# A change to a kernel

A Trainium2 kernel in Tile. Each change is traced through the code before it is run; then its result is given, and at the end why.

## The inputs

From the reference program:

~~~python
kernel_name = 'mk_perceiver_d4_seqx_r4_52ba4f'
~~~

The reference program's inputs, by name, type and shape:

~~~text
x: float32 [16, 64, 256]
ctx_1024: float32 [16, 1601, 256]
mask_BxSxS2_bk1: bool [16, 64, 1601]
mask_1xSxS2_ff0: float32 [1, 64, 1601]
L0_attn_wq: float32 [256, 64]
L0_attn_bq: float32 [64]
L0_attn_wqc: float32 [64, 128]
L0_attn_bqc: float32 [128]
L0_attn_wqr: float32 [256, 128]
L0_attn_bqr: float32 [128]
L0_attn_wkv: float32 [256, 64]
L0_attn_bkv: float32 [64]
L0_attn_wkr: float32 [256, 128]
L0_attn_bkr: float32 [128]
L0_attn_wkc: float32 [64, 128]
L0_attn_bkc: float32 [128]
L0_attn_wv: float32 [64, 256]
L0_attn_bv: float32 [256]
L0_attn_wo: float32 [256, 256]
L0_attn_bo: float32 [256]
L0_ffn_Wg: float32 [8, 256]
L0_ffn_W1: float32 [8, 682, 256]
L0_ffn_W2: float32 [8, 682, 256]
L0_ffn_W3: float32 [8, 256, 682]
L1_xattn_Wq: float32 [256, 512]
L1_xattn_Wk: float32 [256, 512]
L1_xattn_Wv: float32 [256, 512]
L1_xattn_Wo: float32 [512, 256]
L1_xattn_bo: float32 [256]
L1_attn_w_qkv: float32 [768, 256]
L1_attn_b_qkv: float32 [768]
L1_attn_w_out: float32 [256, 256]
L1_attn_b_out: float32 [256]
L1_ffn_w1: float32 [1024, 256]
L1_ffn_conv_w: float32 [1024, 1, 3]
L1_ffn_conv_b: float32 [1024]
L1_ffn_w2: float32 [256, 1024]
L2_xattn_kernel_q: float32 [1, 1, 256, 256]
L2_xattn_kernel_k: float32 [1, 1, 256, 256]
L2_xattn_kernel_v: float32 [1, 1, 256, 256]
L2_xattn_bias_q: float32 [256]
L2_xattn_bias_k: float32 [256]
L2_xattn_bias_v: float32 [256]
L2_attn_Wq: float32 [256, 256]
L2_attn_Wk: float32 [256, 256]
L2_attn_Wv: float32 [256, 256]
L2_attn_Wfc: float32 [256, 256]
L2_attn_bfc: float32 [256]
L2_attn_gamma: float32 [256]
L2_attn_beta: float32 [256]
L2_ffn_wg_red: float32 [16, 256]
L2_ffn_wg: float32 [8, 16]
L2_ffn_w1: float32 [8, 256, 1024]
L2_ffn_b1: float32 [8, 1024]
L2_ffn_w2: float32 [8, 1024, 256]
L2_ffn_b2: float32 [8, 256]
L3_attn_cpe1_w: float32 [256, 1, 3]
L3_attn_cpe1_b: float32 [256]
L3_attn_norm1_g: float32 [256]
L3_attn_norm1_b: float32 [256]
L3_attn_in_w: float32 [256, 256]
L3_attn_in_b: float32 [256]
L3_attn_actp_w: float32 [256, 256]
L3_attn_actp_b: float32 [256]
L3_attn_dwc_w: float32 [256, 1, 3]
L3_attn_dwc_b: float32 [256]
L3_attn_qk_w: float32 [256, 512]
L3_attn_qk_b: float32 [512]
L3_attn_lepe_w: float32 [256, 1, 3]
L3_attn_lepe_b: float32 [256]
L3_attn_out_w: float32 [256, 256]
L3_attn_out_b: float32 [256]
L3_attn_cpe2_w: float32 [256, 1, 3]
L3_attn_cpe2_b: float32 [256]
L3_attn_norm2_g: float32 [256]
L3_attn_norm2_b: float32 [256]
L3_attn_fc1_w: float32 [256, 1024]
L3_attn_fc1_b: float32 [1024]
L3_attn_fc2_w: float32 [1024, 256]
L3_attn_fc2_b: float32 [256]
L3_ffn_router_w: float32 [8, 256]
L3_ffn_w1: float32 [8, 256, 1024]
L3_ffn_w2: float32 [8, 1024, 256]
~~~

## The kernel

This version passes the check below. Parts that the changes do not touch are left out, as marked.

~~~python
import math
import numpy as np
import concourse.bass as bass
import concourse.tile as tile
from concourse import mybir
F32 = mybir.dt.float32
U8 = mybir.dt.uint8
U32 = mybir.dt.uint32
AF = mybir.ActivationFunctionType
ALU = mybir.AluOpType
AX = mybir.AxisListType
PSUM = bass.MemoryType.PSUM
P = 128
B, S, D = 16, 64, 256
NT = B * S // P
NTOK = B * S
# ... lines 17 to 23 left out
E = 8
CAP = max(1, int(1.25 * NTOK / E * 2))
SPARE = P
HIDP = 768
# ... lines 28 to 33 left out
def _constants():
    p = np.arange(P)
    cols, at = [], {}
    def put(name, a):
        a = np.asarray(a, np.float64).reshape(P, -1)
        n = sum(c.shape[1] for c in cols)
        at[name] = (n, a.shape[1])
        cols.append(a)
    same = (p[:, None] // S) == (p[None, :] // S)
# ... lines 43 to 51 left out
    put("spare", NTOK + p[:, None])
# ... lines 53 to 70 left out
    return np.ascontiguousarray(np.concatenate(cols, 1).astype(np.float32)), at
# ... lines 72 to 86 left out
def _layout(inp):
# ... lines 88 to 92 left out
    out = {
        "x": np.ascontiguousarray(a["x"].reshape(NTOK, D)),
# ... lines 95 to 119 left out
    def rows(*mats):
        parts = [m.reshape(E, -1, P, m.shape[2]).transpose(0, 2, 1, 3).reshape(E * P, -1) for m in mats]
# ... lines 122 to 126 left out
    out["L0_experts"] = rows(
# ... lines 128 to 130 left out
    out["L2_experts"] = rows(a["L2_ffn_w1"], a["L2_ffn_w2"], a["L2_ffn_b1"].reshape(E, 8 * P, 1))
    out["L3_experts"] = rows(a["L3_ffn_w1"], a["L3_ffn_w2"])
    pv = []
    for name, n in _PVEC:
# ... lines 135 to 141 left out
        assert v.shape == (P, n), (name, v.shape)
        pv.append(v)
# ... lines 144 to 147 left out
class Net:
# ... lines 149 to 162 left out
    def mm(self, out, lhsT, rhs, start=True, stop=True):
        self.pinned(self.nc.tensor.matmul(out, lhsT, rhs, start=start, stop=stop))
    def tr(self, out, in_):
        n = in_.shape[0]
        self.pinned(self.nc.tensor.transpose(out, in_, self.ident[:n, :n]))
    def psum(self, pool, shape, tag):
        return pool.tile(shape, F32, tag=tag, name=tag)
# ... lines 170 to 177 left out
    def load_constants(self, pool):
# ... lines 179 to 183 left out
        self.cst = pool.tile([P, io["cst"].shape[1]], F32, tag="cst", name="cst")
# ... lines 185 to 209 left out
    def slot(self, pool, tag, parts):
# ... lines 211 to 213 left out
        for src in parts:
            k, n = src.shape
            full, rest = divmod(k, P)
            nch = full + (rest > 0)
# ... lines 218 to 222 left out
            if rest:
                self.nc.sync.dma_start(v[:rest, full, :], src[full * P :, :])
            views.append(v)
# ... lines 226 to 234 left out
    def layernorm(self, small, src, out, eps=1e-5):
# ... lines 236 to 263 left out
    def ready_all(self):
# ... lines 265 to 267 left out
        for h in range(2):
# ... lines 269 to 278 left out
            parts.append((mv, rs))
# ... lines 280 to 323 left out
    def norm_T(self, wk, pp, tag):
        xnT = wk.tile([P, 2, NTOK], F32, tag="xnT", name="xnT")
# ... lines 326 to 337 left out
    def project_T(self, ps, w, xT, cols, tok):
        n = w.shape[1]
        for kc in range(n):
            self.mm(ps, w[:, kc, cols], xT[:, kc, tok], kc == 0, kc == n - 1)
    def project_N(self, ps, xT, t, w, cols=slice(None)):
        n = w.shape[1]
        for kc in range(n):
            self.mm(ps, xT[:, kc, t * P : (t + 1) * P], w[:, kc, cols], kc == 0, kc == n - 1)
    def probs_T(self, sp, pst, Sx, bias, scale, total):
        nc = self.nc
        nc.scalar.activation(Sx, Sx, AF.Exp, bias=bias, scale=scale, accum_out=total)
# ... lines 349 to 360 left out
    def L0_xattn(self, _):
        nc, tc = self.nc, self.tc
        with (
            tc.tile_pool(name="l0x", bufs=1) as wk,
            tc.tile_pool(name="l0xm", bufs=4) as small,
        ):
# ... lines 367 to 373 left out
            ):
# ... lines 375 to 379 left out
                def fetch(b):
                    m8 = sp.tile([P, S2], U8, tag="m8", name="m8", bufs=1)
                    nc.sync.dma_start(m8[0:S], self.io["mask0"][b])
                    nc.sync.dma_start(m8[S:P], self.io["mask0"][b])
                    cn, cT = self.load_ctx(b, "ctx_ones")
                    for kc in range(2):
                        state[2 * b + kc] = dict(b=b, kc=kc, cn=cn, cT=cT, m8=m8, S=[])
# ... lines 387 to 399 left out
                def scores(u, c):
# ... lines 401 to 413 left out
                    st["S"].append(Sx)
# ... lines 415 to 439 left out
                def turn(u, c):
                    st = state[u]
                    Sx = st["S"][c]
                    if c == 3:
                        kn = _key_rows(12)
                        ps = self.psum(pst, [P, 4, P], "pst")
                        for j in range(4):
                            self.tr(ps[:kn, j, :], Sx[:, j, 3 * P : 3 * P + kn])
                        st["tail"] = sp.tile([P, 4, P], F32, tag="PTt", name="PTt")
                        self.pinned(nc.scalar.activation(st["tail"][:kn], ps[:kn], AF.Exp))
                    st["PT"] = []
                    for j in range(4):
                        ps = self.psum(pst, [P, 3, P], "pst")
                        for i in range(3):
                            self.tr(ps[:, i, :], Sx[:, j, i * P : (i + 1) * P])
                        PT = sp.tile([P, 3, P], F32, tag="PT", name="PT", bufs=8)
                        self.pinned(nc.scalar.activation(PT, ps, AF.Exp))
                        st["PT"].append(PT)
# ... lines 458 to 501 left out
                fetch(0)
                prepare(0)
                for n in range(N + 9):
                    if n % 8 == 0 and n // 8 + 1 < B:
                        fetch(n // 8 + 1)
# ... lines 507 to 512 left out
                    if 0 <= n - 5 < N:
                        turn(*divmod(n - 5, 4))
# ... lines 515 to 525 left out
    def L1_xattn(self, w):
        nc, tc = self.nc, self.tc
        Wq, WkT, Wv, Wo = w
        HD, G, LAG = 64, 2, 16
        pin = self.pinned
        with (
            tc.tile_pool(name="l1x", bufs=1) as wk,
            tc.tile_pool(name="l1xm", bufs=4) as small,
        ):
            qT = wk.tile([P, 4, NTOK], F32, tag="qT", name="qT")
# ... lines 536 to 552 left out
            ):
                self.fixed = True
                qk, cT, cn, top, low, acc, Z, ZT = {}, {}, {}, {}, {}, {}, {}, {}
                tiles, oT = {}, {}
# ... lines 557 to 571 left out
                def scores(b, kt):
# ... lines 573 to 579 left out
                    st = tiles[b, kt] = ring.tile([P, 512], F32, tag="st", name="st")
# ... lines 581 to 586 left out
                def turn(b):
                    ps = self.psum(pst, [P, 4, P], "pst")
                    for g in range(4):
                        self.tr(ps[:, g, :], top[b][:, g * P : (g + 1) * P])
                    nm = small.tile([P, 4], F32, tag="nm", name="nm")
                    pin(nc.vector.tensor_reduce(nm, ps, AX.X, ALU.max, negate=True))
                    top[b] = sp.tile([P, 4, P], F32, tag="diag", name="diag", bufs=1)
                    pin(nc.vector.tensor_tensor(
                        top[b], self.ident.unsqueeze(1).to_broadcast([P, 4, P]),
                        nm.unsqueeze(2).to_broadcast([P, 4, P]), ALU.mult,
                    ))
# ... lines 598 to 602 left out
                def lower(b, kt):
                    kn = _key_rows(kt)
                    st = tiles[b, kt][:kn]
                    pin(nc.vector.tensor_tensor(st, st, low[b][:kn], ALU.add))
                    pin(nc.scalar.activation(st, st, AF.Exp, scale=HD**-0.5))
                def values(b, kt):
                    kn = _key_rows(kt)
                    st = tiles.pop((b, kt))
# ... lines 611 to 636 left out
                def heads(b):
                    if b % 2 == 0:
                        oT[b // 2] = sp.tile([P, 4, P], F32, tag="oT", name="oT")
                    po = self.psum(pst, [P, 4, S], "pst")
                    for j in range(4):
                        for c in range(2):
                            for i in range(2):
                                h = 2 * j + i
                                self.mm(
                                    po[i * HD : (i + 1) * HD, j, :],
# ... lines 647 to 649 left out
                    pin(nc.vector.tensor_copy(
                        oT[b // 2][:, :, (b % 2) * S : (b % 2 + 1) * S], po
# ... lines 652 to 658 left out
                def at(t, fn, *args):
                    extra.setdefault(t, []).append((fn, args))
                at(3, self.add_bias, 2)
                for b in range(B):
                    t = NKT * b
                    at(t + NKT, turn, b)
# ... lines 665 to 672 left out
                def fetch(b):
                    (cT[b],) = self.slot(self.stream, "ctxT", (self.io["ctxT"][b],))
# ... lines 675 to 682 left out
                fetch(0)
                for j in range(4):
                    keys(0, j)
                for t in range(NKT * B + LAG + 3):
                    b, kt = divmod(t, NKT)
                    if b + 1 < B and kt == 0:
                        fetch(b + 1)
# ... lines 690 to 704 left out
    def L2_xattn(self, w):
# ... lines 706 to 708 left out
        with (
            tc.tile_pool(name="l2x", bufs=1) as wk,
            tc.tile_pool(name="l2xm", bufs=4) as small,
        ):
            qT = wk.tile([P, 2, NTOK], F32, tag="qT", name="qT")
# ... lines 714 to 725 left out
            with (
# ... lines 727 to 729 left out
                tc.tile_pool(name="l2x_o", bufs=1, space=PSUM) as pso,
            ):
# ... lines 732 to 779 left out
                def outputs(t, two):
                    po = self.psum(pso, [P, D], "pso")
                    for kt in range(NKT):
                        kn = _key_rows(kt)
                        for i, (L, v) in enumerate(two):
                            self.mm(
                                po[i * S : (i + 1) * S, :], L[:kn, kt, :], v[:kn, kt, :],
                                kt == 0, kt == NKT - 1,
                            )
                    nc.vector.scalar_tensor_tensor(
                        self.x[:, t, :], po, 0.0, self.x[:, t, :], ALU.max, ALU.add
# ... lines 791 to 793 left out
                for b in range(B):
# ... lines 795 to 799 left out
                    two.append((logits(b, kT), v))
# ... lines 801 to 804 left out
    def L3_xattn(self, _):
        nc, tc = self.nc, self.tc
        with (
            tc.tile_pool(name="l3x", bufs=1) as wk,
            tc.tile_pool(name="l3xs", bufs=2) as sp,
            tc.tile_pool(name="l3xm", bufs=4) as small,
        ):
            xnT = wk.tile([P, 2, NTOK], F32, tag="xnT", name="xnT")
# ... lines 813 to 902 left out
        py = self.psum(pst, [P, D], "pst")
# ... lines 904 to 918 left out
    def two_values(self, V, t, pp, xT, w, bias):
        n, k = w.shape[1], xT.shape[0]
        bias = bias.rearrange("p (a i f) -> p a i f", i=2, f=16)
        ps = self.psum(pp, [P, 2, 8, 2, 16], "pst")
        for u in range(2):
            for kc in range(n):
                self.mm(
                    ps[:, u].rearrange("p a i f -> p (a i f)"),
                    xT[:, kc, (t + u) * P : (t + u + 1) * P], w[:k, kc, :],
# ... lines 928 to 937 left out
    def L0_attn(self, w):
        nc, tc = self.nc, self.tc
        wq, wkv, wqc, wkc, wqr, wkr, wv, wo = w
        with (
            tc.tile_pool(name="l0a", bufs=1) as wk,
            tc.tile_pool(name="l0am", bufs=4) as small,
            tc.tile_pool(name="l0a_s", bufs=1, space=PSUM) as pss,
        ):
            S4 = self.psum(pss, [P, 4, 2, 2, 2, S], "S4")
            qT = wk.tile([P, 2, NTOK], F32, tag="qT", name="qT")
            k2 = wk.tile([P, 2, 2, NTOK], F32, tag="k2", name="k2")
# ... lines 949 to 953 left out
            ):
# ... lines 955 to 957 left out
                cl = [wn.tile([64, 1, NTOK], F32, tag=f"cl{d}", name="cl") for d in range(2)]
# ... lines 959 to 1021 left out
            ):
# ... lines 1023 to 1048 left out
                def turn(t):
                    Sx = state[t]
                    PT = sp.tile([P, 8, P], F32, tag="PT", name="PT")
                    for g in range(2):
                        ps = self.psum(pst, [P, 4, P], "pst")
                        for i in range(4):
                            self.tr(ps[:, i, :], Sx[:, 4 * g + i, :])
                        self.pinned(nc.scalar.copy(PT[:, 4 * g : 4 * g + 4, :], ps))
                    state[t] = PT
# ... lines 1058 to 1067 left out
                for n in range(NT + 5):
# ... lines 1069 to 1076 left out
                    if 0 <= n - 2 < NT:
                        turn(n - 2)
# ... lines 1079 to 1103 left out
    def elu1_T(self, sp, out, ps, bias, shape):
        nc = self.nc
        e = sp.tile(shape, F32, tag="elu_e", name="elu_e")
# ... lines 1107 to 1113 left out
    def L1_attn(self, w):
# ... lines 1115 to 1117 left out
        with (
            tc.tile_pool(name="l1a", bufs=1) as wk,
            tc.tile_pool(name="l1a_s", bufs=1, space=PSUM) as pss,
        ):
            S4 = self.psum(pss, [P, 4, 2, 2, 2, S], "S4")
            qT = wk.tile([P, 2, NTOK], F32, tag="qT", name="qT")
# ... lines 1124 to 1204 left out
    def L2_attn(self, w):
        nc, tc, pin = self.nc, self.tc, self.pinned
        Wq, Wk, Wv, Wfc = w
        with (
            tc.tile_pool(name="l2a", bufs=1) as wk,
# ... lines 1210 to 1213 left out
            tc.tile_pool(name="l2a_o", bufs=1, space=PSUM) as pso,
        ):
# ... lines 1216 to 1218 left out
            qT = wk.tile([P, 2, NTOK], F32, tag="qT", name="qT")
            kT = wk.tile([P, 2, NTOK], F32, tag="kT", name="kT")
# ... lines 1221 to 1244 left out
            def last(t):
                ps = self.psum(pso, [P, D], "py")
# ... lines 1247 to 1263 left out
            def attend(t):
                rec = small.tile([P, 1], F32, tag="rec", name="rec")
                pin(nc.vector.reciprocal(rec, tot[t]))
                ps = self.psum(pso, [P, D], "av")
# ... lines 1268 to 1282 left out
            def turn(t):
                ps = self.psum(pst, [P, P], "pst")
                self.tr(ps, Sx[t])
                Sx[t] = sp.tile([P, P], F32, tag="PT", name="PT")
                pin(nc.scalar.copy(Sx[t], ps))
# ... lines 1288 to 1292 left out
            for n in range(NT + 5):
                for lag, fn in (
                    (0, scores), (5, last), (4, back), (3, normal), (2, attend), (1, turn),
                    (0, values),
                ):
                    if 0 <= n - lag < NT:
                        fn(n - lag)
            self.fixed = False
    def first_max(self, small, lg, m, oh):
        nc = self.nc
        shape = [P, NT, E]
        nc.vector.tensor_reduce(m, lg, AX.X, ALU.max)
        nc.vector.tensor_tensor(oh, lg, m.to_broadcast(shape), ALU.is_equal)
        nc.vector.scalar_tensor_tensor(
            oh, oh, -float(E), self.c("iota8").unsqueeze(1).to_broadcast(shape), ALU.mult, ALU.add
        )
        lo = small.tile([P, NT, 1], F32, tag="first", name="first", bufs=2)
        nc.vector.tensor_reduce(lo, oh, AX.X, ALU.min)
        nc.vector.tensor_tensor(oh, oh, lo.to_broadcast(shape), ALU.is_equal)
    def top2(self, small, lg):
        nc = self.nc
        oh = small.tile([P, 2 * NT, E], F32, tag="oh", name="oh")
        gate = small.tile([P, 2 * NT], F32, tag="gate", name="gate")
        m = small.tile([P, 2, NT, 1], F32, tag="m", name="m")
        self.first_max(small, lg, m[:, 0], oh[:, :NT, :])
        lg2 = small.tile([P, NT, E], F32, tag="lg2", name="lg2")
        nc.vector.scalar_tensor_tensor(lg2, oh[:, :NT, :], -BIG, lg, ALU.mult, ALU.add)
        self.first_max(small, lg2, m[:, 1], oh[:, NT:, :])
        e2 = small.tile([P, NT], F32, tag="e2", name="e2")
        nc.vector.tensor_tensor(e2, m[:, 1, :, 0], m[:, 0, :, 0], ALU.subtract)
        nc.scalar.activation(e2, e2, AF.Exp)
        g1, g2 = gate[:, :NT], gate[:, NT:]
        nc.vector.tensor_scalar(g1, e2, 1.0, None, ALU.add)
        nc.vector.reciprocal(g1, g1)
        nc.vector.tensor_tensor(g2, e2, g1, ALU.mult)
        return oh, gate
    def places(self, small, pp, oh, K):
        nc = self.nc
        G, pad = K * NT, 8
        flat = oh.rearrange("p g e -> p (g e)")
        ps = self.psum(pp, [P, G, E], "pst")
        self.mm(ps.rearrange("p g e -> p (g e)"), self.c("ones"), flat)
        within = self.psum(pp, [P, G, E], "pst")
        self.mm(within.rearrange("p g e -> p (g e)"), self.c("tri"), flat)
        cum = [small.tile([P, pad + G, E], F32, tag=f"cum{i}", name="cum") for i in range(2)]
        for c in cum:
            nc.vector.memset(c[:, :pad, :], 0.0)
        nc.vector.tensor_copy(cum[0][:, pad:, :], ps)
        step = 1
        while step < G:
            nc.vector.tensor_tensor(
                cum[1][:, pad:, :], cum[0][:, pad:, :], cum[0][:, pad - step : pad - step + G, :],
                ALU.add,
            )
            cum.reverse()
            step *= 2
        place = small.tile([P, G, E], F32, tag="place", name="place")
        nc.vector.tensor_tensor(place, within, cum[0][:, pad - 1 : pad - 1 + G, :], ALU.add)
        return place, cum[0][:, pad + NT - 1, :], cum[0][:, pad + G - 1, :]
    def slots(self, small, pp, oh, gate, place, count, K, tiles):
        nc = self.nc
        G = K * NT
        full = small.tile([P, E, 8], F32, tag="full", name="full")
        nc.vector.tensor_tensor(
            full, count.unsqueeze(2).to_broadcast([P, E, 8]),
            self.c("steps").unsqueeze(1).to_broadcast([P, E, 8]), ALU.is_gt,
        )
        num = small.tile([P, E], F32, tag="num", name="num")
        nc.vector.tensor_reduce(num, full, AX.X, ALU.add)
        before = full
        nc.vector.tensor_tensor(
            before, num.unsqueeze(1).to_broadcast([P, E, E]),
            self.c("below").rearrange("p (a b) -> p a b", b=E), ALU.mult,
        )
        base = small.tile([P, E], F32, tag="base", name="base")
        nc.vector.tensor_reduce(base, before, AX.X, ALU.add)
        end = small.tile([P, E], F32, tag="end", name="end")
        nc.vector.tensor_tensor(end, base, num, ALU.add)
        past = small.tile([P, tiles, E], F32, tag="past", name="past")
        nc.vector.tensor_tensor(
            past, self.c("iota24")[:, :tiles].unsqueeze(2).to_broadcast([P, tiles, E]),
            end.unsqueeze(1).to_broadcast([P, tiles, E]), ALU.is_ge,
        )
        who = small.tile([P, tiles], F32, tag="who", name="who")
# ... lines 1377 to 1382 stand in the diff
        lo = small.tile([P, G], F32, tag="slot", name="slot")
        nc.vector.tensor_reduce(lo, place, AX.X, ALU.add)
        hi = small.tile([P, G], F32, tag="hi", name="hi")
        nc.vector.tensor_scalar(hi, lo, 1.0 / P, -63.5 / P, ALU.mult, ALU.add)
        nc.vector.tensor_scalar(hi, hi, MAGIC, MAGIC, ALU.add, ALU.subtract)
        nc.vector.scalar_tensor_tensor(lo, hi, -float(P), lo, ALU.mult, ALU.add)
        V = small.tile([P, 3, G, tiles], F32, tag="V", name="V")
        shape = [P, G, tiles]
        nc.vector.tensor_tensor(
            V[:, 2], self.c("iota24")[:, :tiles].unsqueeze(1).to_broadcast(shape),
            hi.unsqueeze(2).to_broadcast(shape), ALU.is_equal,
        )
        nc.gpsimd.tensor_tensor(V[:, 1], V[:, 2], gate.unsqueeze(2).to_broadcast(shape), ALU.mult)
        for k in range(K):
            g = slice(k * NT, (k + 1) * NT)
            nc.vector.tensor_tensor(
                V[:, 0, g], V[:, 2, g], self.c("tok").unsqueeze(2).to_broadcast([P, NT, tiles]),
                ALU.mult,
            )
        ps = self.psum(pp, [P, 3, tiles], "pst")
        for g in range(0, G, 4):
            R = small.tile([P, 4, P], F32, tag="R", name="R", bufs=2)
            nc.vector.tensor_tensor(
                R, self.c("iota128").unsqueeze(1).to_broadcast([P, 4, P]),
                lo[:, g : g + 4].unsqueeze(2).to_broadcast([P, 4, P]), ALU.is_equal,
            )
            for i in range(4):
                self.mm(ps, R[:, i, :], V[:, :, g + i, :], g + i == 0, g + i == G - 1)
        spare = self.c("spare")
        none = small.tile([P, tiles], F32, tag="none", name="none")
        nc.vector.tensor_scalar(none, ps[:, 2, :], -1.0, 1.0, ALU.mult, ALU.add)
        nc.vector.tensor_scalar(none, none, spare, None, ALU.mult)
        token = small.tile([P, tiles], U32, tag="token", name="token")
# ... lines 1416 to 1425 stand in the diff
        def fetch(i, rows):
            W = wp.tile([P, width], F32, tag="W", name="W", bufs=3)
            r = nc.values_load(
                rows[0:1, i : i + 1], [mybir.EngineType.SP], min_val=0, max_val=(E - 1) * P
            )
            for o in (slice(0, cols), slice(cols, width)):
                nc.sync.dma_start(W[:, o], self.io[weights][bass.ds(r, P), o])
            return W
        def gather(i):
            xs = sp.tile([P, D], F32, tag="xs", name="xs", bufs=3)
            nc.gpsimd.indirect_dma_start(
                xs, None, xin, bass.IndirectOffsetOnAxis(token[:, i : i + 1], 0),
                bounds_check=NTOK + SPARE - 1,
            )
            return xs
        def turn(xs):
            ps = self.psum(pst, [P, 2, P], "pst")
            for kc in range(2):
                self.tr(ps[:, kc, :], xs[:, kc * P : (kc + 1) * P])
            xT = sp.tile([P, 2, P], F32, tag="xT", name="xT")
            self.evac(xT, ps)
            return xT
        self.fixed = True
        W, xs = {0: fetch(0, rows)}, [gather(0), gather(1)]
# ... lines 1450 to 1463 stand in the diff
            for c in range(n):
                self.mm(po, hT[:, c, :], W2[:, c, :], c == 0, c == n - 1)
            y = sp.tile([P, D], F32, tag="y", name="y")
            nc.vector.tensor_scalar(y, po, share[:, i : i + 1], None, ALU.mult)
            nc.gpsimd.indirect_dma_start(
# ... lines 1469 to 1474 stand in the diff
                self.x[:, t : t + 2, :],
                total[t * P : (t + 2) * P, :].rearrange("(t p) d -> p t d", p=P),
            )
        if name != "l3":
            self.ready_all()
    def gate_logits(self, name, small, pst):
        nc, pin = self.nc, self.pinned
        xin = self.dram.tile([NTOK + SPARE, D], F32, tag=f"{name}i", name=f"{name}i")
        nc.sync.dma_start(
            xin[NTOK:, :].rearrange("p (a d) -> p a d", d=64),
            self.zero.unsqueeze(1).to_broadcast([P, D // 64, 64]),
        )
        lg = small.tile([P, NT, E], F32, tag="lg", name="lg")
        self.fixed = True
        if name == "l2":
            sq = small.tile([E, 16], F32, tag="sq", name="sq")
            nc.vector.tensor_tensor(sq, self.wg2, self.wg2, ALU.mult)
            nr = small.tile([E, 1], F32, tag="nr", name="nr")
            nc.vector.tensor_reduce(nr, sq, AX.X, ALU.add)
            nc.gpsimd.tensor_tensor(nr, nr, self.c("pow")[:E, 1:2], ALU.pow)
            nc.vector.tensor_scalar(nr, nr, 1e-4, None, ALU.max)
            nc.vector.reciprocal(nr, nr)
            wu = small.tile([E, 16], F32, tag="wu", name="wu")
            nc.vector.tensor_scalar(wu, self.wg2, nr, None, ALU.mult)
            ps = self.psum(pst, [P, E], "pst")
            self.tr(ps[:16, :], wu)
            wuT = small.tile([16, E], F32, tag="wuT", name="wuT")
            nc.vector.tensor_copy(wuT, ps[:16, :])
        turned = {}
        def turn(t):
            nc.sync.dma_start(xin[t * P : (t + 1) * P, :], self.xn[:, t, :])
            ps = self.psum(pst, [P, 2, P], "pst")
            for kc in range(2):
                self.tr(ps[:, kc, :], self.xn[:, t, kc * P : (kc + 1) * P])
            turned[t] = small.tile([P, 2, P], F32, tag="gx", name="gx", bufs=2)
            pin(nc.scalar.copy(turned[t], ps))
        def logits(t):
            xT = turned.pop(t)
            ps = self.psum(pst, [P, P], "pst")
            if name == "l2":
                w = self.gates[:, :, 2 * E : 2 * E + 16]
                for kc in range(2):
                    self.mm(ps[:16, :], w[:, kc, :], xT[:, kc, :], kc == 0, kc == 1)
                xr = small.tile([16, P], F32, tag="xr", name="xr", bufs=2)
                pin(nc.vector.tensor_copy(xr, ps[:16, :]))
                turned[t] = xr
                return
            o = 0 if name == "l0" else E
            for kc in range(2):
                self.mm(ps[:, :E], xT[:, kc, :], self.gates[:, kc, o : o + E], kc == 0, kc == 1)
            pin(nc.vector.tensor_copy(lg[:, t, :], ps[:, :E]))
        def reduced(t):
            if name == "l2":
                ps = self.psum(pst, [P, P], "pst")
                self.mm(ps[:, :E], turned.pop(t), wuT)
                pin(nc.vector.tensor_copy(lg[:, t, :], ps[:, :E]))
        for t in range(NT + 2):
            if t < NT:
                turn(t)
            if 0 <= t - 1 < NT:
                logits(t - 1)
            if 0 <= t - 2 < NT:
                reduced(t - 2)
            if t == 3:
                self.normalise()
        self.fixed = False
        return xin, lg
    def two_choices(self, small, pst, oh, gate, cap=None):
        nc = self.nc
        place, one, count = self.places(small, pst, oh, 2)
        if cap is not None:
            own = small.tile([P, 2 * NT, E], F32, tag="own", name="own")
            nc.vector.tensor_copy(own[:, :NT, :], place[:, :NT, :])
            nc.vector.tensor_tensor(
                own[:, NT:, :], place[:, NT:, :], one.unsqueeze(1).to_broadcast([P, NT, E]),
                ALU.subtract,
            )
            nc.vector.scalar_tensor_tensor(own, own, float(cap), oh, ALU.is_le, ALU.mult)
            kept = small.tile([P, 2 * NT], F32, tag="kept", name="kept")
            nc.vector.tensor_reduce(kept, own, AX.X, ALU.add)
            nc.vector.tensor_tensor(gate, gate, kept, ALU.mult)
        return self.slots(small, pst, oh, gate, place, count, 2, 23)
    def L0_ffn(self, _):
        nc, tc = self.nc, self.tc
        with (
            tc.tile_pool(name="l0f", bufs=1) as wk,
# ... lines 1561 to 1565 left out
            tc.tile_pool(name="l0f_o", bufs=2, space=PSUM) as pso,
        ):
            xin, lg = self.gate_logits("l0", small, pst)
            slots = self.two_choices(small, pst, *self.top2(small, lg))
            def hidden(W, xT):
                W1 = W[:, : 2 * HIDP].rearrange("p (c n) -> p c n", n=HIDP)
                W2 = W[:, 2 * HIDP : 4 * HIDP].rearrange("p (c n) -> p c n", n=HIDP)
                hT = sp.tile([P, NC0, P], F32, tag="hT", name="hT")
                for g in range(0, NC0, 3):
                    p1 = self.psum(psh, [P, 3, P], "p1")
                    p2 = self.psum(psh, [P, 3, P], "p2")
                    for w, ps in ((W1, p1), (W2, p2)):
                        for c in range(3):
                            cols = slice((g + c) * P, (g + c + 1) * P)
                            self.project_T(ps[:, c, :], w, xT, cols, slice(None))
                    s = sp.tile([P, 3, P], F32, tag="s", name="s", bufs=1)
                    nc.scalar.activation(s, p1, AF.Silu)
                    nc.vector.tensor_tensor(hT[:, g : g + 3, :], p2, s, ALU.mult)
                return hT
            self.experts(
                "l0", xin, slots, "L0_experts", 4 * HIDP + NC0 * D, 4 * HIDP, 23, wk, sp, pst, pso, hidden
            )
    def L2_ffn(self, _):
        nc, tc = self.nc, self.tc
        shape = [P, NT, E]
        with (
            tc.tile_pool(name="l2f", bufs=1) as wk,
# ... lines 1593 to 1597 left out
            tc.tile_pool(name="l2f_o", bufs=2, space=PSUM) as pso,
        ):
            xin, lg = self.gate_logits("l2", small, pst)
            m = small.tile([P, NT, 1], F32, tag="m", name="m")
            oh = small.tile(shape, F32, tag="oh", name="oh")
            self.first_max(small, lg, m, oh)
            nc.vector.tensor_tensor(lg, lg, m.to_broadcast(shape), ALU.subtract)
# ... lines 1605 to 1608 left out
            place, _one, count = self.places(small, pst, oh, 1)
            slots = self.slots(small, pst, oh, score[:, :, 0], place, count, 1, 15)
            gate = small.tile(shape, F32, tag="gate", name="gate")
            nc.vector.tensor_tensor(gate, oh, score.to_broadcast(shape), ALU.mult)
            gT = small.tile([E, NTOK], F32, tag="gT", name="gT")
# ... lines 1614 to 1622 left out
            self.experts(
                "l2", xin, slots, "L2_experts", 4104, 2048, 15, wk, sp, pst, pso,
                self.gelu_hidden(sp, psh, 4096),
            )
    def gelu_hidden(self, sp, psh, bias=None):
        nc = self.nc
        def hidden(W, xT):
            W1 = W[:, :2048].rearrange("p (c n) -> p c n", n=1024)
            hT = sp.tile([P, 8, P], F32, tag="hT", name="hT")
            for g in range(0, 8, 4):
                ps = self.psum(psh, [P, 4, P], "psh")
                for c in range(4):
                    cols = slice((g + c) * P, (g + c + 1) * P)
                    self.project_T(ps[:, c, :], W1, xT, cols, slice(None))
                if bias is None:
                    nc.scalar.activation(hT[:, g : g + 4, :], ps, AF.Gelu)
                else:
                    for c in range(4):
                        b = W[:, bias + g + c : bias + g + c + 1]
                        nc.scalar.activation(hT[:, g + c, :], ps[:, c, :], AF.Gelu, bias=b)
            return hT
        return hidden
    def L3_ffn(self, _):
        nc, tc = self.nc, self.tc
        with (
            tc.tile_pool(name="l3f", bufs=1) as wk,
# ... lines 1649 to 1653 left out
            tc.tile_pool(name="l3f_o", bufs=2, space=PSUM) as pso,
        ):
            xin, lg = self.gate_logits("l3", small, pst)
            slots = self.two_choices(small, pst, *self.top2(small, lg), cap=CAP)
            self.experts(
                "l3", xin, slots, "L3_experts", 4096, 2048, 23, wk, sp, pst, pso,
# ... lines 1660 to 1664 left out
    def quant_parts(self, pp, w, tag):
# ... lines 1666 to 1669 left out
        def mean():
            ps = self.psum(pp, [P, 1], tag)
            self.mm(ps, self.c("ones"), a[:, 0:1])
            pin(nc.vector.tensor_scalar(m, ps, 1.0 / (P * w.shape[1]), 1e-5, ALU.mult, ALU.max))
# ... lines 1674 to 1694 left out
    def quant_x(self, k):
        nc = self.nc
        self.quant_next = k + 1
        if k < NT:
            self.xscale[k] = self.token_scale(self.xn[:, k, :], "xs")
# ... lines 1700 to 1704 left out
        if 0 <= k - 2 < NT:
            xt = self.xn[:, k - 2, :]
            self.pinned(nc.vector.tensor_scalar(
                xt, xt, MAGIC, self.xscale.pop(k - 2)[:, 0:1], ALU.subtract, ALU.mult
# ... lines 1709 to 1715 left out
    def L1_ffn(self, _):
        nc, tc = self.nc, self.tc
        w1, w2 = self.w1, self.w2
        NH, NU, U = 8, 4, 256
        pin = self.pinned
        cw, cb = self.pv("L1_ffn_conv_w"), self.pv("L1_ffn_conv_b")
        with (
            tc.tile_pool(name="l1f", bufs=2) as wk,
            tc.tile_pool(name="l1fs", bufs=2) as sp,
            tc.tile_pool(name="l1f_p", bufs=3, space=PSUM) as pp,
            tc.tile_pool(name="l1f_n", bufs=1, space=PSUM) as pn,
        ):
# ... lines 1728 to 1731 left out
            xT, hT, conv, nat, sc, hb, po = {}, {}, {}, {}, {}, {}, {}
            def turn_x(u):
# ... lines 1734 to 1740 left out
                xT[u] = wk.tile([P, 2, U], F32, tag="xT", name="xT")
                pin(nc.scalar.copy(xT[u], ps))
            def rows(n, i):
                u, g = divmod(n, 4)
                c = 2 * g + i
                return (
                    hT[u][:, c, :].rearrange("p (b s) -> p b s", s=S),
                    conv[n][:, i, :].rearrange("p (b s) -> p b s", s=S), c,
                )
            def first(n):
                u, g = divmod(n, 4)
                if g == 0:
                    hT[u] = wk.tile([P, NH, U], F32, tag="hT", name="hT", bufs=3)
                ps = conv[n] = self.psum(pp, [P, 2, U], "ps")
                for i in range(2):
                    c = 2 * g + i
                    self.project_T(ps[:, i, :], w1, xT[u], slice(c * P, (c + 1) * P), slice(None))
                for i in range(2):
                    o, p, c = rows(n, i)
# ... lines 1760 to 1762 left out
            def outer(n):
                for i in range(2):
                    o, p, c = rows(n, i)
# ... lines 1766 to 1773 left out
            def gate(n):
                u, g = divmod(n, 4)
                o = hT[u][:, 2 * g : 2 * g + 2, :]
                pin(nc.scalar.activation(o, o, AF.Silu))
            def natural(t):
                u, i = divmod(t, 2)
                nat[t] = self.psum(pn, [P, NH, P], "nat")
                for c in range(NH):
                    self.tr(nat[t][:, c, :], hT[u][:, c, i * P : (i + 1) * P])
# ... lines 1783 to 1798 left out
            def second(t, h):
                if h == 0:
                    po[t] = self.psum(pn, [P, D], "po")
                for c in range(4 * h, 4 * h + 4):
                    self.mm(po[t], hb[t][:, c, :], w2[:, c, :], c == 0, c == NH - 1)
            def into_x(t):
                pin(nc.vector.scalar_tensor_tensor(
                    self.x[:, t, :], po[t], sc[t][:, 0:1], self.x[:, t, :], ALU.mult, ALU.add
# ... lines 1807 to 1855 left out
    def L3_attn(self, w):
# ... lines 1857 to 1859 left out
        NH, NU, U = 8, 4, 256
# ... lines 1861 to 1863 left out
        with (
            tc.tile_pool(name="l3a", bufs=NU) as wk,
            tc.tile_pool(name="l3as", bufs=2) as sp,
            tc.tile_pool(name="l3am", bufs=4) as small,
            tc.tile_pool(name="l3a_p", bufs=8, space=PSUM) as pp,
        ):
# ... lines 1870 to 1881 left out
            def project(w, src, c0=0):
                ps = bank()
                for c in range(2):
                    cols = slice(c0 + c * P, c0 + (c + 1) * P)
                    self.project_T(ps[:, c, :], w, src, cols, slice(None))
# ... lines 1887 to 1918 left out
            def norm(conv, tag, extra=None):
                out, nat, due = [], [], None
                ahead = conv(0)
                for u in range(NU + 1):
                    now = None
                    if u < NU:
                        src = ahead
                        if u + 1 < NU:
                            ahead = conv(u + 1)
                        ps = turned(src, to_nat)
                        now = measure(ps)
                        nat.append(ps)
                    if due is not None:
                        n = wk.tile([P, 2, U], F32, tag=tag, name=tag)
                        normal(n, *due)
                        out.append(n)
# ... lines 1935 to 1962 left out
            for u in range(NU):
# ... lines 1964 to 1970 left out
                x0T.append(T("a"))
# ... lines 1972 to 1980 left out
            def first(u):
                x1T.append(T("c"))
# ... lines 1983 to 1992 left out
            for u in range(NU):
                xnT.append(T("b"))
                scaled(xnT[u], turned(n1[u], to_feat), pv("norm1_g"), pv("norm1_b"))
            xi0 = []
            for u in range(NU):
                ps = project(in_w, xnT[u])
                xi0.append(T("a"))
                pin(nc.vector.tensor_tensor(xi0[u], ps, wide(pv("in_b")), ALU.add))
            xi = []
            for u in range(NU):
                xi.append(T("e"))
# ... lines 2004 to 2010 left out
            for u in range(NU):
# ... lines 2012 to 2016 left out
                qT.append(T("d"))
# ... lines 2018 to 2028 left out
                v.append(T("a"))
                pin(nc.scalar.copy(v[u], ps))
                k.append(T("f"))
                pin(nc.vector.scalar_tensor_tensor(k[u], e, 1.0, z, ALU.min, ALU.max))
                lepe.append(self.xn[:, 2 * u : 2 * u + 2, :])
# ... lines 2034 to 2039 left out
            for u in range(NU):
                ps = project(actp_w, xnT[u])
                act.append(T("b"))
                biased(act[u], ps, AF.Silu, pv("actp_b"))
            kvm = {}
            def products(u):
                pk = [self.psum(pp, [P, 2, 2, P], "ps") for _ in range(2)]
                for i in range(2):
                    for c in range(2):
                        for r in range(2):
                            rows, cols = slice(r * S, r * S + S), slice(c * P, (c + 1) * P)
                            self.mm(pk[r][:, i, c, :], k[u][rows, i, cols], v[u][rows, i, cols])
# ... lines 2052 to 2104 left out
            for u in range(NU):
                ps = project(out_w, y[u])
                x2T.append(T("a"))
# ... lines 2108 to 2112 left out
                x3T.append(T("d"))
# ... lines 2114 to 2124 left out
            xn2T, hT = [], {}
            for u in range(NU):
                xn2T.append(T("c"))
                scaled(xn2T[u], turned(n2[u], to_feat), pv("norm2_g"), pv("norm2_b"))
            def hidden(u):
                hT[u] = sp.tile([P, NH, U], F32, tag="hT", name="hT")
                for g in range(0, NH, 2):
                    ps = project(FC1, xn2T[u], g * P)
                    for c in range(2):
                        pin(nc.scalar.activation(
                            hT[u][:, g + c, :], ps[:, c, :], AF.Gelu,
                            bias=pv("fc1_b")[:, g + c : g + c + 1],
                        ))
            def output(u):
                for i in range(2):
                    po = self.psum(pp, [P, D], "ps")
                    self.project_N(po, hT[u], i, FC2)
                    self.finish_x(2 * u + i, po)
            for u in range(NU + 1):
                if u < NU:
                    hidden(u)
# ... lines 2146 to 2152 left out
    def run(self, out, stages=STAGES):
        tc = self.tc
        with (
            tc.tile_pool(name="const", bufs=1) as const,
            tc.tile_pool(name="stat", bufs=3) as self.stat,
            tc.tile_pool(name="dram", bufs=1, space=bass.MemoryType.DRAM) as self.dram,
            tc.tile_pool(name="wst", bufs=2) as self.wpool,
            tc.tile_pool(name="stream", bufs=2) as self.stream,
        ):
# ... lines 2162 to 2167 left out
            for i, name in enumerate(stages):
# ... lines 2169 to 2171 left out
                getattr(self, name)(held.pop(name))
# ... lines 2173 to 2176 left out
def build(nc, arrays, stages=Net.STAGES):
    io = {}
    for name, a in arrays.items():
        dt = U8 if a.dtype == bool else F32
        io[name] = nc.dram_tensor(f"in_{name}_dram", a.shape, dt, kind="ExternalInput").ap()
    out = nc.dram_tensor("out_0_dram", (NTOK, D), F32, kind="ExternalOutput").ap()
# ... lines 2183 to 2192 left out
~~~

## The check

Each version is built for the chip and then run in the instruction-level simulator with its race detector on. The run must end, and the outputs must be finite and agree with the reference within bounds. A version can fail by a data race, a semaphore race, a deadlock, NaN or inf, wrong values, a read of memory that it has not written, or a refusal by the build. The simulator fills memory that was never written with NaN and refuses most reads of bytes that still belong to an earlier tile. Tile gives a tile its slot at its first write; tiles of one tag take their slots in the order in which the code first writes them, while other ready work may be reordered; a deadlock over slots is found when the kernel is built.

## Change 1, to the kernel above

~~~diff
--- before.py
+++ after.py
@@ -1377,6 +1377,8 @@
         nc.vector.tensor_reduce(who, past, AX.X, ALU.add)
         rows = small.tile([P, tiles], U32, tag="rows", name="rows")
         nc.vector.tensor_scalar(rows, who, float(E - 1), float(P), ALU.min, ALU.mult)
+        used = small.tile([P, 1], U32, tag="used", name="used")
+        nc.vector.tensor_copy(used, end[:, E - 1 : E])
         nc.vector.tensor_scalar(base, base, float(P), -1.0, ALU.mult, ALU.add)
         nc.vector.tensor_tensor(place, place, base.unsqueeze(1).to_broadcast([P, G, E]), ALU.add)
         nc.vector.tensor_tensor(place, place, oh, ALU.mult)
@@ -1416,10 +1418,10 @@
         nc.vector.tensor_tensor(token, ps[:, 0, :], none, ALU.add)
         share = small.tile([P, tiles], F32, tag="share", name="share")
         nc.vector.tensor_copy(share, ps[:, 1, :])
-        return rows, token, share
+        return rows, token, share, used
     def experts(self, name, xin, slots, weights, width, cols, tiles, wp, sp, pst, pso, hidden):
         nc = self.nc
-        rows, token, share = slots
+        rows, token, share, used = slots
         total = self.dram.tile([NTOK + SPARE, D], F32, tag=f"{name}o", name=f"{name}o")
         nc.sync.dma_start(total[:NTOK, :].rearrange("(t p) d -> p t d", p=P), self.x)
         nc.sync.dma_start(total[NTOK:, :], xin[NTOK:, :])
@@ -1450,14 +1452,12 @@
         rest = sp.tile([P, tiles], U32, tag="rest", name="rest", bufs=1)
         self.pinned(nc.gpsimd.tensor_copy(rest, rows))
         W[1] = fetch(1, rest)
-        xT = turn(xs.pop(0))
-        for i in range(tiles):
-            if i + 2 < tiles:
-                W[i + 2] = fetch(i + 2, rest)
-                xs.append(gather(i + 2))
-            hT = hidden(W[i], xT)
-            if i + 1 < tiles:
-                xT = turn(xs.pop(0))
+        xT = [turn(xs.pop(0))]
+        def tile(i, ahead):
+            ahead(i + 2)
+            hT = hidden(W[i], xT.pop())
+            if xs:
+                xT.append(turn(xs.pop(0)))
             n = hT.shape[1]
             W2 = W.pop(i)[:, cols : cols + n * D].rearrange("p (c n) -> p c n", n=D)
             po = self.psum(pso, [P, D], "pso")
@@ -1469,6 +1469,31 @@
                 total, bass.IndirectOffsetOnAxis(token[:, i : i + 1], 0), y, None,
                 bounds_check=NTOK + SPARE - 1, compute_op=ALU.add,
             )
+        def ahead(i):
+            if i < tiles:
+                W[i] = fetch(i, rest)
+                xs.append(gather(i))
+        sure = tiles - (E - 1)
+        for i in range(sure):
+            tile(i, ahead if i + 2 < sure else lambda i: None)
+        count = nc.values_load(used[0:1, 0:1], min_val=sure, max_val=tiles)
+        def alone(i, W):
+            hT = hidden(W, turn(gather(i)))
+            n = hT.shape[1]
+            W2 = W[:, cols : cols + n * D].rearrange("p (c n) -> p c n", n=D)
+            po = self.psum(pso, [P, D], "pso")
+            for c in range(n):
+                self.mm(po, hT[:, c, :], W2[:, c, :], c == 0, c == n - 1)
+            y = sp.tile([P, D], F32, tag="y", name="y")
+            nc.vector.tensor_scalar(y, po, share[:, i : i + 1], None, ALU.mult)
+            nc.gpsimd.indirect_dma_start(
+                total, bass.IndirectOffsetOnAxis(token[:, i : i + 1], 0), y, None,
+                bounds_check=NTOK + SPARE - 1, compute_op=ALU.add,
+            )
+        for i in range(sure, tiles):
+            Wi = fetch(i, rest)
+            with self.tc.If(count > i):
+                alone(i, Wi)
         self.fixed = False
         for t in range(0, NT, 2):
             nc.sync.dma_start(
~~~

### Trace

1. The hunks in order.
 - `slots` gains `used`, a [P,1] U32 tile under a new tag in `small`, copied from `end[:, E - 1 : E]`.
 - The return and the unpack in `experts` both grow to four names.
 - The loop becomes `tile(i, ahead)`, with `xT` a list.
 - The scatter is kept, and `ahead`, `sure`, a register `count`, `alone` and an `If` loop are added. Tags touched: W (bufs=3), xs (bufs=3), xT, hT, y, rest, PSUM `pst`, `pso` and whatever `hidden` uses, plus DRAM `total`.

2. Does every caller of `slots` cope with four values? `two_choices` returns `self.slots(...)` whole. L0 and L3 pass `slots` through to `experts`, and L2 does the same with `slots = self.slots(...)`. `rows, token, share, used = slots` matches the new return, so no arity fault appears.

3. Who writes `used`, and from what? `end = base + num` is written by a VectorE `tensor_tensor` before the copy. The tile is F32 [P, E], and column 7 exists. `base` is overwritten only after the copy, by `tensor_scalar(base, base, float(P), -1.0 ...)`, and `end` is not overwritten at all. The copy is F32 to U32 of a small integer in SBUF, a legal VectorE cast; `rows` is likewise written as U32. Sources and destination are [P,1]. Tile orders the same-engine read-after-write, which the Trainium skill's Vector engine page says the DRAIN alone would not.

4. Is `end[7]` the number of used tiles? `num` counts the steps below the expert's count, over 8 steps. The constant `steps` is in left-out lines; the existing placement needs `num` to be the tile count of each expert. `base` sums `num` of experts selected by `below`, so `end` at expert 7 is the total. `past` uses the same `end` with `is_ge` to name each tile's expert, so tiles at or above `end[7]` get 8, clamped to 7 in `rows`.

5. Do the bounds hold? Top-2: `first_max` gives exactly one expert per choice, so the counts sum to 2 * 1024 = 2048. The sum of ceilings is at least 2048/128 = 16. With eight experts the excess is below 8, so at most 23. `sure = 23 - 7 = 16`, and `max_val=23`. Top-1: 1024/128 = 8, at most 15, `sure = 15 - 7 = 8`. In L3 the cap multiplies only `gate`; `count` is taken from `places` on the full `oh`, so the sum stays 2048. Both limits of `values_load` hold.

6. Is a skipped tile harmless? For i >= count, no token has `hi == i`. Column i of V is zero, `ps[:, 1, i]` is 0, and `share` is 0. `none` is 1, so `token` is NTOK + p. The old work added zero to the spare rows of `total`, which are not read back: the final load takes `total[t * P : (t + 2) * P, :]` for t below 8. Skipping changes no value that is read.

7. The unconditional loop for tiles=23. Before it: W holds 0 and 1, and xs = [g0, g1]. After the first turn: xT = [T0], xs = [g1].
 - i=0: 0 + 2 < 16, so `ahead(2)` makes W[2] and g2. `xT.pop()` gives T0; g1 is turned; xs = [g2]. W.pop(0).
 - i=7: W[9] and g9 are made, T7 is used, g8 is turned, xs = [g9].
 - i=13: 15 < 16, so W[15] and g15 are made; g14 is turned; xs = [g15].
 - i=14: 16 is not below 16, so the lambda runs. T14 is used and g15 turned; xs is empty.
 - i=15: T15 is used; `if xs` is false. W.pop(15) exists.
 The same for tiles=15 ends with i=7. No tile is missed or used twice. The parameter `ahead` shadows the closure name, and the closure is looked up when `tile(i, ahead ...)` is called, after its definition.

8. Can the W ring stall? At i=0, W[2] is the third live tile of three slots. At i=1, W[3] waits for W[0], whose last read is in the matmuls of tile 0, written earlier. `fetch(16)` follows tile 15, whose reads come first, and takes the slot of W[13]. In the tail, each `fetch(i, rest)` precedes its own If. `fetch(19)` needs the slot of W[16], whose only readers are inside the If for 16, earlier in code. No consumer waits on a later producer.

9. Is the W load legal when its consumer is skipped? With count=16, W[16] is loaded and nothing reads it; `fetch(19)` writes the same slot. That write-after-write is between two DMAs on SP, and the Trainium skill's DMA page says the queue does not order them, so a semaphore wait is needed outside the If. The tracking is by tile access, and both fetches are outside the If, so the dependency is on the main path. How waits inside a skipped branch are accounted for is unprinted. The conditional form is a Tile construct whose block is scheduled as one unit, and Tile owns all semaphores.

10. Tiles first written inside an If: xs, xT, the `pst` tile of `turn`, hT, y, `po`, and the hidden buffers. Each is consumed in the same body. Slots pass to the next body through releases that Tile generates. If body 16 runs, its y feeds a scatter-add into `total`; body 17's add must wait for it. Both name `total` as a tile, so Tile sees the dependency. If body 17 is skipped, so are all later ones, since `count > i` is monotone.

11. Does `alone` match `tile`? `hidden(W, turn(gather(i)))` reads `token[:, i : i + 1]` and xin. W2 has the same slice. `n` is NC0 or 8. The first matmul has start=True at c == 0, so stale PSUM bits from a skipped body cannot leak in. The scalar multiply reads PSUM on VectorE, and the scatter is on gpsimd with accumulate, as the DMA page requires.

12. The `count` operand: no engine list is given, so every engine is expected to hold it for the branch. It reads partition 0 of `used`, which is the same on all partitions because `ones` sums over partitions. `tc.If(count > i)` with i from 16 to 22 is an ordinary register comparison.

13. `self.fixed` stays True through the Ifs, and `mm` and `tr` call `pinned`. The body of `pinned` is left out. If it links one TensorE instruction to the previous across If boundaries, the edge points backward in code order, as data edges over the same boundary do; no cycle follows from printed lines.

14. Space: `used` adds a few bytes per partition; the total cannot be formed.

15. Weighing: arithmetic, bounds, lists and rings close. The riskiest new access is `fetch(i + 3)` overwriting a W slot whose readers may be skipped, with the chained accumulates into `total` beside it. Both close on `Wi = fetch(i, rest)` standing outside `with self.tc.If(count > i):` and on Tile tracking the tiles. What remains is the unseen `pinned` across branches and wait accounting at the branch. The forecast is a pass, with moderate confidence.

Verdict before the run: it passes the check (chance of passing: 66 in 100).

### Result

The version passed the check.

## Why change 1 passed

A near version deadlocked:

~~~text
DeadlockException: Deadlock detected!
Tile W_11775 (needed by I-11774, BassTileConditionalBlock from kernel.py::1498) is waiting for a slot of tag 'W' (without tag= or offset=, a tile's tag is its name) of pool 'l0f' (bufs=3); only 2 of that tag's slots are held (by W_11691, W_11705), but this control-flow block can't start until as many are free as its body uses.
If the tiles on a line above must be live at the same time, raise bufs= for their tag or give some of them another tag.
  line 2221, in kernel: build(nc, arrays)
  line 2214, in build: with tile.TileContext(nc) as tc:
~~~

From that version to this one:

~~~diff
--- before.py
+++ after.py
@@ -1478,8 +1478,5 @@
             tile(i, ahead if i + 2 < sure else lambda i: None)
         count = nc.values_load(used[0:1, 0:1], min_val=sure, max_val=tiles)
-        def alone(i):
-            W = Ws.pop()
-            if i + 1 < tiles:
-                Ws.append(fetch(i + 1, rest))
+        def alone(i, W):
             hT = hidden(W, turn(gather(i)))
             n = hT.shape[1]
@@ -1494,11 +1491,8 @@
                 bounds_check=NTOK + SPARE - 1, compute_op=ALU.add,
             )
-        def more(i):
-            if i < tiles:
-                with self.tc.If(count > i):
-                    alone(i)
-                    more(i + 1)
-        Ws = [fetch(sure, rest)]
-        more(sure)
+        for i in range(sure, tiles):
+            Wi = fetch(i, rest)
+            with self.tc.If(count > i):
+                alone(i, Wi)
         self.fixed = False
         for t in range(0, NT, 2):
~~~

The easiest break was the slots of tag `W`, which has `bufs=3`. In the near version `alone(i)` called `fetch(i + 1, rest)`, and `more(i + 1)` stood inside `with self.tc.If(count > i):`. The outermost block therefore contained the fetches for every later tile: six `W` tiles, both for 16 to 22 and for 8 to 14.

`Ws = [fetch(sure, rest)]` held one slot whose reader was inside that block. So that slot stayed held while the `If` nested next inside it, which does not use that tile, waited to start. The message states the deciding rule: the block "can't start until as many are free as its body uses". It names W_11691 and W_11705 as holders; that one of them is the tile from `fetch(sure, rest)` is likely. Six tiles of a tag with three slots would use all three, and the block that the message names could not get them, so the build stopped.

Here `Wi = fetch(i, rest)` stands before each `If`, and the blocks are siblings. A body only reads its `Wi` and writes no tile of tag `W`. When the fourth tail fetch reuses a slot, the block that read it stands earlier in the code. The tags that a body does write, such as `xs` once, have earlier holders whose readers all precede the block. The left-out pool sizes for the hidden tags are settled only by the pass.

Skipped tiles change nothing that is read, because their `share` is 0 and their `token` names spare rows.

The trace in hindsight. The forecast was right. Step 8 touched what decided it: each `fetch(i, rest)` stands before its own If, and the block that reads a `W` slot has ended in the code before the fetch that reuses it. It did not know that a control-flow block waits at its start for the slots that its body uses, so step 10 never counted the slots of tags written inside a body. Steps 4, 9 and 13 rested partly on left-out `steps`, unprinted wait accounting at a skipped branch, and the left-out `pinned`. The result settles all three for the checker on the tested inputs, not for a chip. How many tiles the tested inputs used is not shown, nor whether other counts were run.

To carry over. When work moves under `tc.If`, count for each tag the slots that the whole block uses, nested blocks included (at most `bufs`), and add the slots that stay held by tiles the block does not use: the sum must fit `bufs`. Tiles that follow one another through a slot inside the body do not add up past `bufs`: `s` has `bufs=1` and is written in each pass of the `g` loop of the L0 `hidden`, and this version passed. Fetching before sibling blocks keeps a ring of three sufficient in this case.
